# A change to a kernel

A Trainium2 kernel in raw Bass. Each change is traced through the code before it is run; then its result is given, and at the end why.

## The inputs

From the reference program:

~~~python
kernel_name = 'mk_perceiver_d1_seqx_r4_b5f116'
~~~

The reference program's inputs, by name, type and shape:

~~~text
x: float32 [2, 256, 256]
ctx_1024: float32 [2, 4096, 256]
mask_1x1xSxS2_bk0: bool [1, 1, 256, 4096]
L0_xattn_wq: float32 [256, 256]
L0_xattn_wk: float32 [256, 256]
L0_xattn_wv: float32 [256, 256]
L0_xattn_wo: float32 [256, 256]
L0_attn_Wq: float32 [256, 256]
L0_attn_bq: float32 [256]
L0_attn_Wk: float32 [256, 256]
L0_attn_bk: float32 [256]
L0_attn_Wv: float32 [256, 256]
L0_attn_bv: float32 [256]
L0_ffn_gate_w: float32 [256, 8]
L0_ffn_gate_up_w: float32 [8, 256, 1024]
L0_ffn_down_w: float32 [8, 512, 256]
~~~

## The kernel

This version passes the check below. Parts that the changes do not touch are left out, as marked.

~~~python
from contextlib import ExitStack
import concourse.bass as bass
from concourse import mybir
F32 = mybir.dt.float32
BF16 = mybir.dt.bfloat16
I32 = mybir.dt.int32
U8 = mybir.dt.uint8
ALU = mybir.AluOpType
ACT = mybir.ActivationFunctionType
AX = mybir.AxisListType.X
P = 128
B, Q, E, S = 2, 256, 256, 4096
H, D = 16, 16
NH = B * H
T = B * Q // P
KIN = E // P
CK = 512
NC = S // CK
KT = S // P
UNITS = 8
UK = S // UNITS
UT = UK // P
STEPS = NH * UNITS
GROUP = 16
NE, F = 8, 512
FT = F // P
PARTS = 3
STACK = 6 * D
ROWS = STACK + PARTS
LEAD_A = 14
LEAD_B = 3
DVE_UNITS = (1, 4, 6)
POOL_UNITS = tuple(u for u in range(UNITS) if u not in DVE_UNITS)
BIG = 3.0e38
EPS = 1e-5
SLOTS = 4
LOADS = 6
def perceiver_block(nc, x, ctx_in, mask_q, mask_k, wq, wk, wv, wo, sq, bq, sk, bk, sv, bv, gate_w, up_w, down_w, out):
    k_parts = nc.dram_tensor("k_parts", (PARTS, NH, D, S), BF16, kind="Internal").ap()
    q_parts = nc.dram_tensor("q_parts", (PARTS, NH, D, Q), BF16, kind="Internal").ap()
    with ExitStack() as ctx:
        def sb(name, shape, dt=F32):
            return ctx.enter_context(nc.sbuf_tensor(name, shape, dt))
        def sem(name):
            return ctx.enter_context(nc.semaphore(name))
        V = sb("V", [P, NH, KT, D])
        kst = sb("kst", [P, SLOTS, S], BF16)
        qst = sb("qst", [P, SLOTS, Q], BF16)
        mask_bias = sb("mask_bias", [P, Q // P, S], BF16)
        mask_keep = sb("mask_keep", [P, len(DVE_UNITS), UT, Q], BF16)
        mask_int = sb("mask_int", [P, len(POOL_UNITS), UT, Q], I32)
        probs = sb("probs", [P, 4, UT * Q])
        Vh = sb("Vh", [P, 2, KT, 32])
        unused = sb("unused", [P, 2, UK], BF16)
        xs = sb("xs", [P, T, E])
        xn = sb("xn", [P, T, E])
        xnT = sb("xnT", [P, KIN, B * Q])
        w_q = sb("w_q", [P, KIN, E])
        w_k = sb("w_k", [P, KIN, E])
        w_v = sb("w_v", [P, KIN, E])
        w_o = sb("w_o", [P, KIN, E])
        rest = sb("rest", [P, 2, CK])
# ... lines 63 to 65 left out
        neg_rest = sb("neg_rest", [P, 2, Q // P])
        any_kept = sb("any_kept", [P, NH, Q // P])
        oT = sb("oT", [P, 2, Q])
        O = sb("O", [P, NH, Q // P, D + 1])
        norm = sb("norm", [P, NH, Q // P])
        ident = sb("ident", [P, P])
        ident_bf = sb("ident_bf", [P, P], BF16)
        fold = sb("fold", [P, 32])
        stats = sb("stats", [P, T, 6])
# ... lines 75 to 91 left out
        qp = V_flat[:, half:2 * half].bitcast(BF16)[:, 0:PARTS * KIN * B * Q].rearrange(
            "p (a e t) -> p a e t", a=PARTS, e=KIN)
        raw = probs[:].rearrange("p a k -> p (a k)").bitcast(U8)
        raw_q = raw[:, 0:(Q // P) * S].rearrange("p (t k) -> p t k", t=Q // P)
        raw_k = raw[:, (Q // P) * S:(Q // P) * S + KT * Q].rearrange("p (k q) -> p k q", k=KT)
        up_sb = V_flat[:, 0:2 * KIN * 2 * F].rearrange("p (s a n) -> p s a n", s=2, a=KIN)
        down_sb = V_flat[:, 4096:4096 + 2 * FT * E].rearrange("p (s a n) -> p s a n", s=2, a=FT)
        at = half
        q2T = V_flat[:, at:at + 1024].rearrange("p (a t) -> p a t", a=KIN)
        k2T = V_flat[:, at + 1024:at + 2048].rearrange("p (a t) -> p a t", a=KIN)
        v2 = V_flat[:, at + 2048:at + 3072].rearrange("p (t e) -> p t e", t=T)
        hid = V_flat[:, at + 4096:at + 8192].rearrange("p (s f t) -> p s f t", s=2, f=FT)
        free2 = mask_bias[:].rearrange("p t k -> p (t k)").bitcast(F32)
        attn = free2[:, 0:1024].rearrange("p (t e) -> p t e", t=T)
# ... lines 106 to 110 left out
        ps_a = ctx.enter_context(nc.psum_tensor("ps_a", [P, 2, 512], F32))
        ps_b = ctx.enter_context(nc.psum_tensor("ps_b", [P, 2, 1024], F32))
        ps_v = ctx.enter_context(nc.psum_tensor("ps_v", [P, 512], F32))
        ps_m = ctx.enter_context(nc.psum_tensor("ps_m", [P, 512], F32))
        BANK = [ps_a[:, 0, :], ps_a[:, 1, :], ps_b[:, 0, 0:512], ps_b[:, 0, 512:1024],
                ps_b[:, 1, 0:512], ps_b[:, 1, 512:1024], ps_v[:, :], ps_m[:, :]]
        max_rows = ps_m[STACK:STACK + PARTS, 0:Q]
        o_cols = ps_m[:, Q:Q + 64].rearrange("p (t d) -> p t d", t=2)
        x_in, wq_in, wk_in, wv_in, wo_in, small_in = (sem(n) for n in ("x_in", "wq_in", "wk_in", "wv_in", "wo_in", "small_in"))
        mask_in, self_in, out_done = sem("mask_in"), sem("self_in"), sem("out_done")
        ctx_in_s = [sem(f"ctx_in{j}") for j in range(2)]
        k_out = [[sem(f"k_out{b}{e}") for e in range(2)] for b in range(B)]
        q_out = sem("q_out")
        stack_in = [sem(f"stack_in{j}") for j in range(SLOTS)]
        expert_in = [sem(f"expert_in{j}") for j in range(2)]
        pool_consts, dve_consts, consts, ones_set, dve_own = (sem(n) for n in ("pool_consts", "dve_consts", "consts", "ones_set", "dve_own"))
        var_ready, rstd_ready, xn_ready, xnT_ps, xnT_ready = (sem(n) for n in ("var_ready", "rstd_ready", "xn_ready", "xnT_ps", "xnT_ready"))
        masks_ready = sem("masks_ready")
        k_ps, kh_ready, km_ready, v_ps = (sem(n) for n in ("k_ps", "kh_ready", "km_ready", "v_ps"))
        k_rest = [sem(f"k_rest{j}") for j in range(2)]
        kl_ready = [sem(f"kl_ready{e}") for e in range(2)]
        v_stored = [sem(f"v_stored{j}") for j in range(2)]
        q_ps, q_high, q_split = sem("q_ps"), sem("q_high"), sem("q_split")
        a_ps, tiles_seen, a_max, chain, neg_ready, rows_ps, rows_ready = (sem(n) for n in ("a_ps", "tiles_seen", "a_max", "chain", "neg_ready", "rows_ps", "rows_ready"))
        b_ps, exp_done, pool_masked, dve_masked, pv_done, vh_ready = (sem(n) for n in ("b_ps", "exp_done", "pool_masked", "dve_masked", "pv_done", "vh_ready"))
        oT_ready, o_ps, o_stored = sem("oT_ready"), sem("o_ps"), sem("o_stored")
        attn_ready, aT_ps, aT_ready, wo_ps = (sem(n) for n in ("attn_ready", "aT_ps", "aT_ready", "wo_ps"))
        qk2_ps, qk2_ready, v2_ps, v2_ready = (sem(n) for n in ("qk2_ps", "qk2_ready", "v2_ps", "v2_ready"))
        s2_ps, s2_ready, p2_ready, p2T_ps, p2T_ready, o2_ps = (sem(n) for n in ("s2_ps", "s2_ready", "p2_ready", "p2T_ps", "p2T_ready", "o2_ps"))
        gate_ps, gate_sub, gate_exp = sem("gate_ps"), sem("gate_sub"), sem("gate_exp")
        up_ps, silu_ready, hid_ready, down_ps, summed = (sem(n) for n in ("up_ps", "silu_ready", "hid_ready", "down_ps", "summed"))
        block = ctx.enter_context(nc.Block())
        FIRST, LAST = UNITS, STEPS - 3 * UNITS
        def masked_by(s):
            own = [u for u in range(UNITS) if (u in DVE_UNITS) == (s % UNITS in DVE_UNITS)]
            return len(own), (s // UNITS) * len(own) + own.index(s % UNITS) + 1
        @block.sync
        def _(sp):
            for b in range(B):
                for e in range(2):
                    sp.sem_inc(k_out[b][e], 1)
            sp.dma_start(ctx_buf[:, 0], ctx_in[0]).then_inc(ctx_in_s[0], 16)
            sp.dma_start(w_k[:], wk).then_inc(wk_in, 16)
            sp.dma_start(w_v[:], wv).then_inc(wv_in, 16)
            sp.dma_start(ctx_buf[:, 1], ctx_in[1]).then_inc(ctx_in_s[1], 16)
            sp.dma_start(xs[:], x.rearrange("(t p) e -> p t e", p=P)).then_inc(x_in, 16)
            sp.dma_start(w_q[:], wq).then_inc(wq_in, 16)
            sp.dma_start(raw_q, mask_q.rearrange("(t p) k -> p t k", p=P)).then_inc(mask_in, 16)
            sp.dma_start(raw_k, mask_k.rearrange("(t p) q -> p t q", p=P)).then_inc(mask_in, 16)
            sp.dma_start(w_o[:], wo).then_inc(wo_in, 16)
            sp.dma_start(bias_qk[:, 0, :], bq).then_inc(small_in, 16)
# ... lines 162 to 164 left out
            def store_k(b, i, j):
                for e in range(2):
                    sp.wait_ge(kl_ready[e], i * 2 + (NC * b + j + 2))
                    rows = k_parts[:, b * H + e * 8:b * H + e * 8 + 8].rearrange("a h d k -> (h d) a k")
                    sp.dma_start(rows[:, :, bass.ds((i * 2 + j) * CK, CK)], kp[:, e]).then_inc(k_out[b][e], 16)
            def load_chunk(b, i, j):
                sp.wait_ge(v_ps, i * 4 + 2 * (NC * b + j + 1))
                sp.dma_start(ctx_buf[:, j], ctx_in[i * 2 + (NC * b + j + 2)]).then_inc(ctx_in_s[j], 16)
            def load_stacks(n, slot):
                sp.dma_start(kst[0:48, slot, :], k_parts[0:3, n]).then_inc(stack_in[slot], 16)
                sp.dma_start(kst[48:80, slot, :], k_parts[0:2, n]).then_inc(stack_in[slot], 16)
                sp.dma_start(kst[80:96, slot, :], k_parts[0, n]).then_inc(stack_in[slot], 16)
                sp.dma_start(qst[0:48, slot, :], q_parts[0:1, n].broadcast_to([3, D, Q])).then_inc(stack_in[slot], 16)
                sp.dma_start(qst[48:80, slot, :], q_parts[1:2, n].broadcast_to([2, D, Q])).then_inc(stack_in[slot], 16)
                sp.dma_start(qst[80:96, slot, :], q_parts[2, n]).then_inc(stack_in[slot], 16)
            with sp.Fori(0, NC // 2) as i:
                for j in range(2):
                    store_k(0, i, j)
                    load_chunk(0, i, j)
            for e in range(KIN):
                sp.wait_ge(q_split, e + 1)
                for a in range(PARTS):
                    to = q_parts[a].rearrange("(b h) d q -> (h d) b q", b=B)[e * P:(e + 1) * P]
                    sp.dma_start(to, qp[:, a, e, :].rearrange("p (b q) -> p b q", b=B)).then_inc(q_out, 16)
            sp.wait_ge(q_out, 16 * PARTS * KIN)
            for e in range(2):
# ... lines 191 to 200 left out
            for e in range(2):
                sp.wait_ge(k_out[1][e], 16 * NC + 1)
            for n in range(2, SLOTS):
                load_stacks(n, n)
            sp.dma_start(w_q[:], sq).then_inc(self_in, 16)
            sp.dma_start(w_k[:], sk).then_inc(self_in, 16)
            sp.dma_start(w_v[:], sv).then_inc(self_in, 16)
            with sp.Fori(0, NH // SLOTS - 1) as i:
                for slot in range(SLOTS):
                    n = sp.snap(i * SLOTS + (SLOTS + slot))
                    sp.wait_ge(b_ps, i * (SLOTS * UNITS) + (slot + 1) * UNITS)
                    load_stacks(n, slot)
            def load_expert(e, s):
                sp.dma_start(up_sb[:, s], up_w[e]).then_inc(expert_in[s], 16)
                sp.dma_start(down_sb[:, s], down_w[e].rearrange("(a p) n -> p a n", p=P)).then_inc(expert_in[s], 16)
            sp.wait_ge(vh_ready, H)
            for e in range(2):
                load_expert(e, e)
            with sp.Fori(0, NE // 2 - 1) as i:
                for s in range(2):
                    e = sp.snap(i * 2 + (s + 2))
                    sp.wait_ge(down_ps, i * (2 * T) + (s + 1) * T)
                    load_expert(e, s)
            sp.wait_ge(summed, NE * T + 1)
            sp.dma_start(out.rearrange("(t p) e -> p t e", p=P), xs[:]).then_inc(out_done, 16)
            sp.wait_ge(out_done, 16)
        @block.gpsimd
        def _(pool):
            for e in range(2):
                pool.sem_inc(kl_ready[e], 1)
            pool.memset(neg_half[:], -0.5).then_inc(pool_consts, 1)
            pool.memset(ident[:], 0.0).then_inc(pool_consts, 1)
            pool.memset(fold[:], 0.0).then_inc(pool_consts, 1)
            pool.memset(group_bias[:], 0.0).then_inc(pool_consts, 1)
            pool.wait_ge(pool_consts, 4)
            pool.affine_select(out=ident[:], in_=ident[:], compare_op=ALU.not_equal, fill=1.0, base=0,
                               pattern=[[-1, P]], channel_multiplier=1).then_inc(consts, 1)
            def rstds(n):
                pool.wait_ge(var_ready, n + 1)
                pool.tensor_tensor(rstd[:], var_eps[:], neg_half[:], ALU.pow).then_inc(rstd_ready, 1)
            rstds(0)
            for g in range(4):
                pool.affine_select(out=fold[:], in_=fold[:], compare_op=ALU.not_equal, fill=1.0, base=-32 * g,
                                   pattern=[[-1, 32]], channel_multiplier=1).then_inc(pool_consts, 1)
                pool.wait_ge(pool_consts, 5 + g)
            pool.affine_select(out=group_bias[:], in_=group_bias[:], compare_op=ALU.is_ge, fill=-BIG, base=0,
                               pattern=[[-GROUP, P // GROUP], [0, GROUP]], channel_multiplier=1).then_inc(pool_consts, 1)
            pool.wait_ge(pool_consts, 9)
            pool.affine_select(out=group_bias[:], in_=group_bias[:], compare_op=ALU.is_ge, fill=-BIG, base=GROUP - 1,
                               pattern=[[GROUP, P // GROUP], [0, GROUP]], channel_multiplier=-1).then_inc(consts, 1)
            pool.wait_ge(consts, 3)
            pool.memset(kst[STACK:ROWS, 0:2, :], 1.0).then_inc(ones_set, 1)
            pool.wait_ge(ones_set, 1)
            for b in range(B):
                with pool.Fori(0, NC // 2) as i:
                    for j in range(2):
                        for e in range(2):
                            pool.wait_ge(km_ready, i * 4 + (2 * NC * b + 2 * j + e + 1))
                            pool.tensor_tensor(kp[:, e, 2, :], rest[:, e, :], kp[:, e, 1, :],
                                               ALU.subtract).then_inc(kl_ready[e], 1)
            pool.wait_ge(v_ps, 2 * B * NC)
            for e in range(2):
                pool.wait_ge(k_out[1][e], 16 * NC + 1)
            pool.memset(kst[STACK:ROWS, 2:4, :], 1.0).then_inc(ones_set, 1)
            pool.wait_ge(ones_set, 2)
            pool.wait_ge(masks_ready, 2)
            with pool.Fori(0, NH) as n:
                for u in range(UNITS):
                    if u not in DVE_UNITS:
                        pool.wait_ge(exp_done, n * UNITS + (u + 1))
                        tile = probs[:, u % 4, :]
                        keep = mask_int[:, POOL_UNITS.index(u)].rearrange("p k q -> p (k q)")
                        pool.tensor_tensor(tile.bitcast(I32), tile.bitcast(I32), keep, ALU.mult).then_inc(pool_masked, 1)
            rstds(1)
            rstds(2)
        @block.scalar
        def _(act):
            act.wait_ge(consts, 1)
            act.activation(ident_bf[:], ident[:], ACT.Copy).then_inc(consts, 1)
            def split_k(b):
                with act.Fori(0, NC // 2) as i:
                    for j in range(2):
                        for e in range(2):
                            act.wait_ge(k_ps, i * 4 + (2 * NC * b + 2 * j + e + 1))
                            act.wait_ge(k_out[b][e], i * 32 + (16 * j + 1))
                            act.activation(kp[:, e, 0, :], BANK[2 * j + e], ACT.Copy).then_inc(kh_ready, 1)
                        for e in range(2):
                            act.wait_ge(k_rest[j], i * 2 + (NC * b + e + 2))
                            act.activation(kp[:, e, 1, :], rest[:, e, :], ACT.Copy).then_inc(km_ready, 1)
            split_k(0)
            def copy_xnT(n, first_bank):
                for t in range(T):
                    act.wait_ge(xnT_ps, T * n + t + 1)
                    act.activation(xnT[:, :, t * P:(t + 1) * P],
                                   BANK[first_bank + t][:, 0:E].rearrange("p (a q) -> p a q", a=KIN),
                                   ACT.Copy).then_inc(xnT_ready, 1)
# ... lines 297 to 305 left out
            def copy_vh(n, p):
                act.activation(Vh[:, p, :, 0:D], V[:, n], ACT.Copy).then_inc(vh_ready, 1)
            def exp_unit(base, g):
                act.wait_ge(b_ps, base + g + 1)
                if g >= 4:
                    act.wait_ge(pv_done, base + (g - 3))
                act.activation(probs[:, g % 4, :], ps_b[:, g % 2, :], ACT.Exp).then_inc(exp_done, 1)
            def copy_rows(base, n):
                act.wait_ge(rows_ps, base + n + 1)
                act.activation(qst[STACK:ROWS, n % SLOTS, :], max_rows, ACT.Copy).then_inc(rows_ready, 1)
            def copy_oT(base, n):
                act.wait_ge(pv_done, base * UNITS + UNITS * (n + 1))
                if n >= 2:
                    act.wait_ge(o_ps, base + (n - 1))
                act.activation(oT[:, n % 2, :], ps_v[:, 0:Q], ACT.Copy).then_inc(oT_ready, 1)
# ... lines 321 to 325 left out
            copy_rows(0, 0)
            for g in range(LEAD_B):
                exp_unit(0, g)
            def step(base, heads, s):
                if s % UNITS == 0 and s > 0:
                    copy_oT(heads, s // UNITS - 1)
                if s % UNITS == 4 and s // UNITS + 1 < NH:
                    copy_rows(heads, s // UNITS + 1)
                if s + LEAD_B < STEPS:
                    exp_unit(base, s + LEAD_B)
                if s % UNITS == 6 and s // UNITS + 1 < NH:
                    n = s // UNITS + 1
                    if n >= 2:
                        act.wait_ge(pv_done, base + UNITS * (n - 1))
                    copy_vh(heads + n, n % 2)
            for s in range(FIRST):
# ... lines 342 to 354 left out
            for m, to in enumerate((q2T, k2T)):
                for e in range(KIN):
                    act.wait_ge(qk2_ps, 2 * m + e + 1)
                    act.activation(to[:, e, :], BANK[4 + 2 * m + e], ACT.Identity,
                                   bias=bias_qk[:, m, e:e + 1]).then_inc(qk2_ready, 1)
            for t in range(T):
                act.wait_ge(s2_ready, t + 1)
# ... lines 362 to 369 left out
            def gates(base, e):
                for f in range(FT):
                    act.wait_ge(up_ps, base * FT + (FT * e + f + 1))
                    act.activation(silu[:, f % 2, :], BANK[2 * (f % 2)], ACT.Silu).then_inc(silu_ready, 1)
            gates(0, 0)
# ... lines 375 to 379 left out
        def _(dve):
            count = [0]
            def link(ins):
                count[0] += 1
                ins.then_inc(dve_own, 1)
                dve.wait_ge(dve_own, count[0])
            def mark(ins):
                count[0] += 1
                ins.then_inc(dve_own, 1)
            def layer_norm(n):
                for t in range(T):
                    mark(dve.bn_stats(stats[:, t, :], xs[:, t, :]))
                dve.wait_ge(dve_own, count[0])
                for t in range(T):
                    mark(dve.bn_aggr(mean_var[:, t, :], stats[:, t, :]))
                dve.wait_ge(dve_own, count[0])
                dve.tensor_scalar(var_eps[:], mean_var[:, :, 1], EPS, None, ALU.add).then_inc(var_ready, 1)
                dve.wait_ge(rstd_ready, n + 1)
                for t in range(T):
                    dve.tensor_scalar(xn[:, t, :], xs[:, t, :], mean_var[:, t, 0:1], rstd[:, t:t + 1],
                                      ALU.subtract, ALU.mult).then_inc(xn_ready, 1)
            for j in range(2):
                dve.sem_inc(k_rest[j], 1)
# ... lines 403 to 406 left out
            def store_kv(b):
                with dve.Fori(0, NC // 2) as i:
                    for j in range(2):
# ... lines 410 to 414 left out
                        for v in range(2):
                            dve.wait_ge(v_ps, i * 4 + (2 * NC * b + 2 * j + v + 1))
                            to = V[:, b * H:(b + 1) * H, bass.ds(i * 8 + (4 * j + 2 * v), 2), :]
                            dve.tensor_copy(to, BANK[4 + 2 * j + v].rearrange("p (k h d) -> p h k d", k=2, h=H)
                                            ).then_inc(v_stored[j], 1)
            store_kv(0)
            for e in range(KIN):
                dve.wait_ge(q_high, e + 1)
                dve.wait_ge(kl_ready[e], NC + 1)
                rest_q = rest[:, e, :]
                link(dve.scalar_tensor_tensor(rest_q, BANK[4 + e], float(D) ** -0.5, qp[:, 0, e, :],
                                              ALU.mult, ALU.subtract))
                link(dve.tensor_copy(qp[:, 1, e, :], rest_q))
                dve.tensor_tensor(qp[:, 2, e, :], rest_q, qp[:, 1, e, :], ALU.subtract).then_inc(q_split, 1)
            dve.wait_ge(mask_in, 32)
            for t in range(Q // P):
                ins = dve.tensor_scalar(mask_bias[:, t, :], raw_q[:, t, :], BIG, -BIG, ALU.mult, ALU.add)
            ins.then_inc(masks_ready, 1)
            for u in range(UNITS):
                to = mask_keep[:, DVE_UNITS.index(u)] if u in DVE_UNITS else mask_int[:, POOL_UNITS.index(u)]
                ins = dve.tensor_copy(to, raw_k[:, u * UT:(u + 1) * UT, :])
            ins.then_inc(masks_ready, 1)
            dve.memset(Vh[:], 0.0).then_inc(dve_consts, 1)
            dve.wait_ge(dve_consts, 1)
            dve.memset(Vh[:, :, :, D:D + 1], 1.0).then_inc(dve_consts, 1)
            for n in range(NE):
                ins = dve.memset(rank[:, n:n + 1], float(NE - n))
            mark(ins)
            mark(dve.memset(ones_row[:], 1.0))
            dve.wait_ge(q_out, 16 * PARTS * KIN)
            store_kv(1)
            def maxima(base, a):
                u, n = a % UNITS, a // UNITS
                for t in range(2):
                    dve.wait_ge(a_ps, base * 2 + (2 * a + t + 1))
                    dve.sem_inc(tiles_seen, 1)
                    dve.tensor_tensor_reduce(unused[:, t, :], ps_a[:, t, :], mask_bias[:, t, u * UK:(u + 1) * UK],
                                             1.0, -BIG, ALU.add, ALU.max,
                                             unit_max[:, n % 2, t, u:u + 1]).then_inc(a_max, 1)
            def negate_max(heads, n):
                p = n % 2
                dve.wait_ge(a_max, heads * 16 + 16 * (n + 1))
                dve.tensor_reduce(head_max[:, p, :], unit_max[:, p], AX, ALU.max).then_inc(chain, 1)
                dve.wait_ge(chain, heads * 4 + (4 * n + 1))
                dve.tensor_scalar(any_kept[:, heads + n, :], head_max[:, p, :], -1e38, None, ALU.is_gt)
                dve.tensor_scalar(neg_parts[:, p, :, 0], head_max[:, p, :], -1.0, None, ALU.mult).then_inc(chain, 1)
                dve.wait_ge(chain, heads * 4 + (4 * n + 2))
                dve.scalar_tensor_tensor(neg_rest[:, p, :], head_max[:, p, :], -1.0, neg_parts[:, p, :, 0],
                                         ALU.mult, ALU.subtract).then_inc(chain, 1)
                dve.wait_ge(chain, heads * 4 + (4 * n + 3))
                dve.tensor_copy(neg_parts[:, p, :, 1], neg_rest[:, p, :]).then_inc(chain, 1)
                dve.wait_ge(chain, heads * 4 + (4 * n + 4))
                dve.tensor_tensor(neg_parts[:, p, :, 2], neg_rest[:, p, :], neg_parts[:, p, :, 1],
                                  ALU.subtract).then_inc(neg_ready, 1)
            def mask_unit(base, g):
                u = g % UNITS
                if u in DVE_UNITS:
                    dve.wait_ge(exp_done, base + g + 1)
                    tile = probs[:, u % 4, :]
                    dve.scalar_tensor_tensor(
                        tile, tile, BIG, mask_keep[:, DVE_UNITS.index(u)].rearrange("p k q -> p (k q)"),
                        ALU.min, ALU.mult).then_inc(dve_masked, 1)
            def store_o(heads, n):
                dve.wait_ge(o_ps, heads + n + 1)
                dve.tensor_copy(O[:, heads + n, :, :], o_cols[:, :, 0:D + 1]).then_inc(o_stored, 1)
            for a in range(UNITS):
                maxima(0, a)
            negate_max(0, 0)
            for a in range(UNITS, LEAD_A):
                maxima(0, a)
            for g in range(LEAD_B - 1):
                mask_unit(0, g)
            def step(base, heads, s):
                if s + 2 < STEPS:
                    mask_unit(base, s + 2)
                if s + LEAD_A < STEPS:
                    maxima(base, s + LEAD_A)
                if s % UNITS == 1 and s // UNITS + 1 < NH:
                    negate_max(heads, s // UNITS + 1)
                if s % UNITS == 3 and s >= UNITS:
                    store_o(heads, s // UNITS - 1)
            for s in range(FIRST):
                step(0, 0, s)
            with dve.Fori(0, (LAST - FIRST) // (2 * UNITS)) as i:
                for s in range(FIRST, FIRST + 2 * UNITS):
                    step(i * (2 * UNITS), i * 2, s)
            for s in range(LAST, STEPS):
                step(0, 0, s)
            store_o(0, NH - 1)
            dve.wait_ge(o_stored, NH)
            link(dve.tensor_tensor(norm[:], O[:, :, :, D], any_kept[:], ALU.mult))
            link(dve.reciprocal(norm[:], norm[:]))
            link(dve.tensor_tensor(norm[:], norm[:], any_kept[:], ALU.mult))
            for b in range(B):
                for t in range(2):
                    dve.tensor_tensor(attn[:, 2 * b + t, :].rearrange("p (h d) -> p h d", h=H),
                                      O[:, b * H:(b + 1) * H, t, 0:D],
                                      norm[:, b * H:(b + 1) * H, t:t + 1].broadcast_to([P, H, D]),
                                      ALU.mult).then_inc(attn_ready, 1)
            for t in range(T):
                dve.wait_ge(wo_ps, t + 1)
                mark(dve.tensor_tensor(xs[:, t, :], xs[:, t, :], BANK[4 + t][:, 0:E], ALU.add))
            dve.wait_ge(dve_own, count[0])
            layer_norm(1)
# ... lines 519 to 523 left out
            for t in range(T):
                dve.wait_ge(s2_ps, t + 1)
                link(dve.tensor_tensor_reduce(s2[:, t, :], BANK[4 + t][:, 0:P], group_b, 1.0, -BIG,
                                              ALU.add, ALU.max, tk[:, 0, t:t + 1]))
                dve.tensor_scalar(tk[:, 1, t:t + 1], tk[:, 0, t:t + 1], -1.0, None, ALU.mult).then_inc(s2_ready, 1)
            dve.wait_ge(p2_ready, T)
            link(dve.reciprocal(tk[:, 3, :], tk[:, 2, :]))
            for t in range(T):
                dve.wait_ge(o2_ps, t + 1)
                mark(dve.scalar_tensor_tensor(xs[:, t, :], BANK[4 + t][:, 256:512], tk[:, 3, t:t + 1], xs[:, t, :],
                                              ALU.mult, ALU.add))
            dve.wait_ge(dve_own, count[0])
            layer_norm(2)
            def wide(col):
                return col.rearrange("p (t o) -> p t o", o=1).broadcast_to([P, T, NE])
            ranks = rank[:].rearrange("p (o n) -> p o n", o=1).broadcast_to([P, T, NE])
            logits = ps_m[:, 0:T * NE].rearrange("p (t n) -> p t n", t=T)
# ... lines 541 to 543 left out
            dve.wait_ge(gate_exp, 1)
            link(dve.tensor_reduce(tk[:, 5, :], lg[:, 1], AX, ALU.add))
            link(dve.reciprocal(tk[:, 5, :], tk[:, 5, :]))
            link(dve.tensor_tensor(lg[:, 2], lg[:, 1], wide(tk[:, 5, :]), ALU.mult))
            def pick(values, best, chosen):
                link(dve.tensor_reduce(tk[:, best, :], values, AX, ALU.max))
                link(dve.tensor_tensor(lg[:, 3], values, wide(tk[:, best, :]), ALU.is_equal))
                link(dve.tensor_tensor(lg[:, 3], lg[:, 3], ranks, ALU.mult))
                link(dve.tensor_reduce(tk[:, 4, :], lg[:, 3], AX, ALU.max))
                link(dve.tensor_tensor(chosen, lg[:, 3], wide(tk[:, 4, :]), ALU.is_equal))
# ... lines 554 to 561 left out
            def hidden(base, e):
                for f in range(FT):
                    dve.wait_ge(silu_ready, base * FT + (FT * e + f + 1))
                    dve.tensor_tensor(hid[:, e % 2, f, :], silu[:, f % 2, :], BANK[2 * (f % 2) + 1],
                                      ALU.mult).then_inc(hid_ready, 1)
            def add_expert(base, e):
                for t in range(T):
                    dve.wait_ge(down_ps, base * T + (T * e + t + 1))
                    dve.scalar_tensor_tensor(xs[:, t, :], BANK[4 + t][:, 0:E], wgt[:, base + e, t:t + 1],
                                             xs[:, t, :], ALU.mult, ALU.add).then_inc(summed, 1)
            hidden(0, 0)
            with dve.Fori(0, NE // 2 - 1) as i:
# ... lines 574 to 580 left out
        def _(pe):
            def transpose_xn(n, first_bank):
                for t in range(T):
                    pe.wait_ge(xn_ready, T * n + t + 1)
                    for a in range(KIN):
                        ins = pe.transpose(BANK[first_bank + t][:, a * P:(a + 1) * P], xn[:, t, a * P:(a + 1) * P],
                                           ident[:])
                    ins.then_inc(xnT_ps, 1)
# ... lines 589 to 624 left out
            def scores_for_max(base, a):
                n, u = a // UNITS, a % UNITS
                slot = n % SLOTS
                if u == 0:
                    pe.wait_ge(stack_in[slot], base * (16 * LOADS // (SLOTS * UNITS)) + 16 * LOADS * (n // SLOTS + 1))
                for t in range(2):
                    if a >= 1:
                        pe.wait_ge(a_max, base * 2 + (2 * a + t - 1))
                    pe.matmul(ps_a[:, t, :], qst[0:STACK, slot, t * P:(t + 1) * P],
                              kst[0:STACK, slot, u * UK:(u + 1) * UK], start=True, stop=True).then_inc(a_ps, 1)
            def turn_max(heads, n):
                pe.wait_ge(neg_ready, heads + n + 1)
                if n >= 2:
                    pe.wait_ge(o_stored, heads + (n - 1))
                for t in range(2):
                    ins = pe.matmul(ps_m[STACK:STACK + PARTS, t * P:(t + 1) * P], neg_parts[:, n % 2, t, 0:PARTS],
                                    ident_bf[:], start=True, stop=True)
                ins.then_inc(rows_ps, 1)
            def scores(base, heads, g):
                n, u = g // UNITS, g % UNITS
                slot = n % SLOTS
                if u == 0:
                    pe.wait_ge(rows_ready, heads + n + 1)
                if g >= 2:
                    pe.wait_ge(exp_done, base + (g - 1))
                for k in range(UT):
                    key = u * UK + k * P
                    ins = pe.matmul(ps_b[:, g % 2, k * Q:(k + 1) * Q], kst[0:ROWS, slot, key:key + P],
                                    qst[0:ROWS, slot, :], start=True, stop=True)
                ins.then_inc(b_ps, 1)
            def values(base, heads, g):
                n, u = g // UNITS, g % UNITS
                per_head, done = masked_by(g)
                pe.wait_ge(dve_masked if u in DVE_UNITS else pool_masked, heads * per_head + done)
                if u == 0:
                    pe.wait_ge(vh_ready, heads + n + 1)
                    if n >= 1:
                        pe.wait_ge(oT_ready, heads + n)
                for k in range(UT):
                    ins = pe.matmul(ps_v[32 * k:32 * k + 32, 0:Q], Vh[:, n % 2, u * UT + k, :],
                                    probs[:, g % 4, k * Q:(k + 1) * Q], start=(u == 0), stop=(u == UNITS - 1))
                ins.then_inc(pv_done, 1)
            def fold_o(heads, n):
                pe.wait_ge(oT_ready, heads + n + 1)
                for t in range(2):
                    ins = pe.matmul(o_cols[:, t, 0:D + 1], oT[:, n % 2, t * P:(t + 1) * P], fold[:, 0:D + 1],
                                    start=True, stop=True)
                ins.then_inc(o_ps, 1)
            for j in range(2):
# ... lines 674 to 681 left out
            for a in range(UNITS, LEAD_A):
                scores_for_max(0, a)
            for g in range(LEAD_B):
                scores(0, 0, g)
            def step(base, heads, s):
                n = s // UNITS
                if s + LEAD_A < STEPS:
                    scores_for_max(base, s + LEAD_A)
                if s % UNITS == 2 and s >= UNITS:
                    fold_o(heads, n - 1)
                if s % UNITS == 4 and n + 1 < NH:
                    turn_max(heads, n + 1)
                if s + LEAD_B < STEPS:
                    scores(base, heads, s + LEAD_B)
                values(base, heads, s)
            for s in range(FIRST):
                step(0, 0, s)
            body = SLOTS * UNITS
            with pe.Fori(0, (LAST - FIRST) // body) as i:
                for s in range(FIRST, FIRST + body):
                    step(i * body, i * SLOTS, s)
            for s in range(LAST, STEPS):
                step(0, 0, s)
            fold_o(0, NH - 1)
            pe.wait_ge(wo_in, 16)
            for t in range(T):
                pe.wait_ge(attn_ready, t + 1)
                for a in range(KIN):
                    ins = pe.transpose(BANK[t][:, a * P:(a + 1) * P], attn[:, t, a * P:(a + 1) * P], ident[:])
                ins.then_inc(aT_ps, 1)
            for t in range(T):
                pe.wait_ge(aT_ready, t + 1)
                for a in range(KIN):
                    ins = pe.matmul(BANK[4 + t][:, 0:E], aT[:, t, a * P:(a + 1) * P], w_o[:, a, :],
                                    start=(a == 0), stop=(a == KIN - 1))
                ins.then_inc(wo_ps, 1)
# ... lines 718 to 727 left out
            for t in range(T):
                for a in range(KIN):
                    pe.matmul(BANK[t][:, 0:E], xnT[:, a, t * P:(t + 1) * P], w_v[:, a, :], start=(a == 0), stop=False)
                pe.matmul(BANK[t][:, 0:E], ones_row[:], bias_v[:], start=False, stop=True).then_inc(v2_ps, 1)
            pe.wait_ge(qk2_ready, 2 * KIN)
            for t in range(T):
# ... lines 734 to 740 left out
                pe.transpose(BANK[t][:, 256:384], p2[:, t, :], ident[:]).then_inc(p2T_ps, 1)
            for t in range(T):
                pe.wait_ge(p2T_ready, t + 1)
                pe.matmul(BANK[4 + t][:, 256:512], p2T[:, t, :], v2[:, t, :], start=True, stop=True).then_inc(o2_ps, 1)
            transpose_xn(2, 0)
            pe.wait_ge(xnT_ready, 3 * T)
            for t in range(T):
                for a in range(KIN):
                    ins = pe.matmul(ps_m[:, t * NE:(t + 1) * NE], xnT[:, a, t * P:(t + 1) * P], w_g[:, a, :],
                                    start=(a == 0), stop=(a == KIN - 1))
            ins.then_inc(gate_ps, 1)
            def up(base, e):
                pe.wait_ge(expert_in[e % 2], base * 16 + 32 * (e // 2 + 1))
                for f in range(FT):
                    if e or f >= 2:
                        pe.wait_ge(hid_ready, base * FT + (FT * e + f - 1))
                    for m in range(2):
                        for a in range(KIN):
                            col = m * F + f * P
                            ins = pe.matmul(BANK[2 * (f % 2) + m], up_sb[:, e % 2, a, col:col + P], xnT[:, a, :],
                                            start=(a == 0), stop=(a == KIN - 1))
                    ins.then_inc(up_ps, 1)
            def down(base, e):
                pe.wait_ge(hid_ready, base * FT + FT * (e + 1))
                pe.wait_ge(summed, base * T + (T * e + 1))
                for t in range(T):
                    for f in range(FT):
                        ins = pe.matmul(BANK[4 + t][:, 0:E], hid[:, e % 2, f, t * P:(t + 1) * P],
                                        down_sb[:, e % 2, f, :], start=(f == 0), stop=(f == FT - 1))
                    ins.then_inc(down_ps, 1)
            up(0, 0)
            pe.wait_ge(gate_sub, 1)
            with pe.Fori(0, NE // 2 - 1) as i:
                for j in range(2):
                    up(i * 2, j + 1)
                    down(i * 2, j)
            up(0, NE - 1)
            down(0, NE - 2)
            down(0, NE - 1)
def kernel(x, ctx_1024, mask_1x1xSxS2_bk0, L0_xattn_wq, L0_xattn_wk, L0_xattn_wv, L0_xattn_wo, L0_attn_Wq,
# ... lines 781 to 785 left out
    def turned(w):
        return np.asarray(w).T.reshape(KIN, P, E).transpose(1, 0, 2)
    mask = np.asarray(mask_1x1xSxS2_bk0).reshape(Q, S)
    chunks = np.asarray(ctx_1024).reshape(B * NC, CK, KIN, P).transpose(0, 3, 2, 1)
    ups = np.asarray(L0_ffn_gate_up_w).reshape(NE, KIN, P, 2 * F).transpose(0, 2, 1, 3)
    arrays = {
# ... lines 792 to 794 left out
        "sv": turned(L0_attn_Wv), "bv": L0_attn_bv,
        "gate_w": L0_ffn_gate_w, "up_w": ups, "down_w": L0_ffn_down_w,
    }
    arrays = {name: np.ascontiguousarray(a) for name, a in arrays.items()}
    nc = bacc.Bacc("TRN2", target_bir_lowering=False, num_devices=1)
    args = {name: nc.dram_tensor(name, a.shape, mybir.dt.from_np(a.dtype), kind="ExternalInput").ap()
            for name, a in arrays.items()}
    out = nc.dram_tensor("out", (B * Q, E), F32, kind="ExternalOutput").ap()
    perceiver_block(nc, out=out, **args)
    got = run_bass_kernel_spmd(nc, [arrays], core_ids=[0])
    return got.results[0]["out"].reshape(B, Q, E)
~~~

## The check

Each version is built for the chip and then run in the instruction-level simulator with its race detector on. The run must end, and the outputs must be finite and agree with the reference within bounds. A version can fail by a data race, a semaphore race, a deadlock, NaN or inf, wrong values, a read of memory that it has not written, or a refusal by the build. The simulator fills memory that was never written with NaN and refuses most reads of bytes that still belong to an earlier tile. The race detector takes semaphore waits and drains, with what follows from them, as order. Queue order serves between TensorE's matmuls and transposes, except in the row-tile case below; on another engine it does not order a compute instruction's write after an earlier compute instruction's read, whatever the distance. It also counts as data races, when nothing orders them, two engines on one PSUM bank and 32-partition quadrant, reads included; two matmuls from different row tiles of one tiling mode into one bank and quadrant; and two Pool instructions in which different Q7 cores both read or both write the same 16 partitions, the cores being counted from each operand's start partition. A wait on an engine's compute instruction covers its earlier compute instructions. Most reads of SBUF or PSUM bytes last written under another tensor's name are refused, padding included.

## Change 1, to the kernel above

~~~diff
--- before.py
+++ after.py
@@ -29,8 +29,8 @@
 ROWS = STACK + PARTS
 LEAD_A = 14
 LEAD_B = 3
-DVE_UNITS = (1, 4, 6)
-POOL_UNITS = tuple(u for u in range(UNITS) if u not in DVE_UNITS)
+PE_UNITS = (1, 4, 6)
+POOL_UNITS = tuple(u for u in range(UNITS) if u not in PE_UNITS)
 BIG = 3.0e38
 EPS = 1e-5
 SLOTS = 4
@@ -47,7 +47,7 @@
         kst = sb("kst", [P, SLOTS, S], BF16)
         qst = sb("qst", [P, SLOTS, Q], BF16)
         mask_bias = sb("mask_bias", [P, Q // P, S], BF16)
-        mask_keep = sb("mask_keep", [P, len(DVE_UNITS), UT, Q], BF16)
+        mask_turned = sb("mask_turned", [P, len(PE_UNITS), UT, Q], BF16)
         mask_int = sb("mask_int", [P, len(POOL_UNITS), UT, Q], I32)
         probs = sb("probs", [P, 4, UT * Q])
         Vh = sb("Vh", [P, 2, KT, 32])
@@ -122,7 +122,8 @@
         k_out = [[sem(f"k_out{b}{e}") for e in range(2)] for b in range(B)]
         q_out = sem("q_out")
         stack_in = [sem(f"stack_in{j}") for j in range(SLOTS)]
-        expert_in = [sem(f"expert_in{j}") for j in range(2)]
+        up_in = [sem(f"up_in{j}") for j in range(2)]
+        down_in = [sem(f"down_in{j}") for j in range(2)]
         pool_consts, dve_consts, consts, ones_set, dve_own = (sem(n) for n in ("pool_consts", "dve_consts", "consts", "ones_set", "dve_own"))
         var_ready, rstd_ready, xn_ready, xnT_ps, xnT_ready = (sem(n) for n in ("var_ready", "rstd_ready", "xn_ready", "xnT_ps", "xnT_ready"))
         masks_ready = sem("masks_ready")
@@ -132,7 +133,7 @@
         v_stored = [sem(f"v_stored{j}") for j in range(2)]
         q_ps, q_high, q_split = sem("q_ps"), sem("q_high"), sem("q_split")
         a_ps, tiles_seen, a_max, chain, neg_ready, rows_ps, rows_ready = (sem(n) for n in ("a_ps", "tiles_seen", "a_max", "chain", "neg_ready", "rows_ps", "rows_ready"))
-        b_ps, exp_done, pool_masked, dve_masked, pv_done, vh_ready = (sem(n) for n in ("b_ps", "exp_done", "pool_masked", "dve_masked", "pv_done", "vh_ready"))
+        b_ps, exp_done, pool_masked, pv_done, vh_ready = (sem(n) for n in ("b_ps", "exp_done", "pool_masked", "pv_done", "vh_ready"))
         oT_ready, o_ps, o_stored = sem("oT_ready"), sem("o_ps"), sem("o_stored")
         attn_ready, aT_ps, aT_ready, wo_ps = (sem(n) for n in ("attn_ready", "aT_ps", "aT_ready", "wo_ps"))
         qk2_ps, qk2_ready, v2_ps, v2_ready = (sem(n) for n in ("qk2_ps", "qk2_ready", "v2_ps", "v2_ready"))
@@ -141,9 +142,6 @@
         up_ps, silu_ready, hid_ready, down_ps, summed = (sem(n) for n in ("up_ps", "silu_ready", "hid_ready", "down_ps", "summed"))
         block = ctx.enter_context(nc.Block())
         FIRST, LAST = UNITS, STEPS - 3 * UNITS
-        def masked_by(s):
-            own = [u for u in range(UNITS) if (u in DVE_UNITS) == (s % UNITS in DVE_UNITS)]
-            return len(own), (s // UNITS) * len(own) + own.index(s % UNITS) + 1
         @block.sync
         def _(sp):
             for b in range(B):
@@ -210,17 +208,21 @@
                     n = sp.snap(i * SLOTS + (SLOTS + slot))
                     sp.wait_ge(b_ps, i * (SLOTS * UNITS) + (slot + 1) * UNITS)
                     load_stacks(n, slot)
-            def load_expert(e, s):
-                sp.dma_start(up_sb[:, s], up_w[e]).then_inc(expert_in[s], 16)
-                sp.dma_start(down_sb[:, s], down_w[e].rearrange("(a p) n -> p a n", p=P)).then_inc(expert_in[s], 16)
+            def load_up(e, s):
+                sp.dma_start(up_sb[:, s], up_w[e]).then_inc(up_in[s], 16)
+            def load_down(e, s):
+                sp.dma_start(down_sb[:, s], down_w[e].rearrange("(a p) n -> p a n", p=P)).then_inc(down_in[s], 16)
             sp.wait_ge(vh_ready, H)
             for e in range(2):
-                load_expert(e, e)
+                load_up(e, e)
+                load_down(e, e)
             with sp.Fori(0, NE // 2 - 1) as i:
                 for s in range(2):
                     e = sp.snap(i * 2 + (s + 2))
+                    sp.wait_ge(up_ps, i * (2 * FT) + (s + 1) * FT)
+                    load_up(e, s)
                     sp.wait_ge(down_ps, i * (2 * T) + (s + 1) * T)
-                    load_expert(e, s)
+                    load_down(e, s)
             sp.wait_ge(summed, NE * T + 1)
             sp.dma_start(out.rearrange("(t p) e -> p t e", p=P), xs[:]).then_inc(out_done, 16)
             sp.wait_ge(out_done, 16)
@@ -266,7 +268,7 @@
             pool.wait_ge(masks_ready, 2)
             with pool.Fori(0, NH) as n:
                 for u in range(UNITS):
-                    if u not in DVE_UNITS:
+                    if u in POOL_UNITS:
                         pool.wait_ge(exp_done, n * UNITS + (u + 1))
                         tile = probs[:, u % 4, :]
                         keep = mask_int[:, POOL_UNITS.index(u)].rearrange("p k q -> p (k q)")
@@ -431,8 +433,11 @@
                 ins = dve.tensor_scalar(mask_bias[:, t, :], raw_q[:, t, :], BIG, -BIG, ALU.mult, ALU.add)
             ins.then_inc(masks_ready, 1)
             for u in range(UNITS):
-                to = mask_keep[:, DVE_UNITS.index(u)] if u in DVE_UNITS else mask_int[:, POOL_UNITS.index(u)]
-                ins = dve.tensor_copy(to, raw_k[:, u * UT:(u + 1) * UT, :])
+                keys = raw_k[:, u * UT:(u + 1) * UT, :]
+                if u in PE_UNITS:
+                    ins = dve.tensor_scalar(mask_turned[:, PE_UNITS.index(u)], keys, BIG, -BIG, ALU.mult, ALU.add)
+                else:
+                    ins = dve.tensor_copy(mask_int[:, POOL_UNITS.index(u)], keys)
             ins.then_inc(masks_ready, 1)
             dve.memset(Vh[:], 0.0).then_inc(dve_consts, 1)
             dve.wait_ge(dve_consts, 1)
@@ -466,14 +471,6 @@
                 dve.wait_ge(chain, heads * 4 + (4 * n + 4))
                 dve.tensor_tensor(neg_parts[:, p, :, 2], neg_rest[:, p, :], neg_parts[:, p, :, 1],
                                   ALU.subtract).then_inc(neg_ready, 1)
-            def mask_unit(base, g):
-                u = g % UNITS
-                if u in DVE_UNITS:
-                    dve.wait_ge(exp_done, base + g + 1)
-                    tile = probs[:, u % 4, :]
-                    dve.scalar_tensor_tensor(
-                        tile, tile, BIG, mask_keep[:, DVE_UNITS.index(u)].rearrange("p k q -> p (k q)"),
-                        ALU.min, ALU.mult).then_inc(dve_masked, 1)
             def store_o(heads, n):
                 dve.wait_ge(o_ps, heads + n + 1)
                 dve.tensor_copy(O[:, heads + n, :, :], o_cols[:, :, 0:D + 1]).then_inc(o_stored, 1)
@@ -482,11 +479,7 @@
             negate_max(0, 0)
             for a in range(UNITS, LEAD_A):
                 maxima(0, a)
-            for g in range(LEAD_B - 1):
-                mask_unit(0, g)
             def step(base, heads, s):
-                if s + 2 < STEPS:
-                    mask_unit(base, s + 2)
                 if s + LEAD_A < STEPS:
                     maxima(base, s + LEAD_A)
                 if s % UNITS == 1 and s // UNITS + 1 < NH:
@@ -647,15 +640,24 @@
                     pe.wait_ge(rows_ready, heads + n + 1)
                 if g >= 2:
                     pe.wait_ge(exp_done, base + (g - 1))
+                if u in PE_UNITS:
+                    bias = mask_turned[:, PE_UNITS.index(u)].rearrange("p k q -> p (k q)")
+                    for c in range(2):
+                        pe.matmul(ps_b[:, g % 2, c * 512:(c + 1) * 512], ident_bf[:],
+                                  bias[:, c * 512:(c + 1) * 512], start=True, stop=False, skip_group_check=True)
                 for k in range(UT):
                     key = u * UK + k * P
                     ins = pe.matmul(ps_b[:, g % 2, k * Q:(k + 1) * Q], kst[0:ROWS, slot, key:key + P],
-                                    qst[0:ROWS, slot, :], start=True, stop=True)
+                                    qst[0:ROWS, slot, :], start=u not in PE_UNITS, stop=True,
+                                    skip_group_check=u in PE_UNITS)
                 ins.then_inc(b_ps, 1)
             def values(base, heads, g):
                 n, u = g // UNITS, g % UNITS
-                per_head, done = masked_by(g)
-                pe.wait_ge(dve_masked if u in DVE_UNITS else pool_masked, heads * per_head + done)
+                if u in POOL_UNITS:
+                    masked = n * len(POOL_UNITS) + POOL_UNITS.index(u) + 1
+                    pe.wait_ge(pool_masked, heads * len(POOL_UNITS) + masked)
+                else:
+                    pe.wait_ge(exp_done, base + (g + 1))
                 if u == 0:
                     pe.wait_ge(vh_ready, heads + n + 1)
                     if n >= 1:
@@ -750,7 +752,7 @@
                                     start=(a == 0), stop=(a == KIN - 1))
             ins.then_inc(gate_ps, 1)
             def up(base, e):
-                pe.wait_ge(expert_in[e % 2], base * 16 + 32 * (e // 2 + 1))
+                pe.wait_ge(up_in[e % 2], base * 8 + 16 * (e // 2 + 1))
                 for f in range(FT):
                     if e or f >= 2:
                         pe.wait_ge(hid_ready, base * FT + (FT * e + f - 1))
@@ -762,6 +764,7 @@
                     ins.then_inc(up_ps, 1)
             def down(base, e):
                 pe.wait_ge(hid_ready, base * FT + FT * (e + 1))
+                pe.wait_ge(down_in[e % 2], base * 8 + 16 * (e // 2 + 1))
                 pe.wait_ge(summed, base * T + (T * e + 1))
                 for t in range(T):
                     for f in range(FT):
~~~

### Trace

1. Hunks in order.
 - `DVE_UNITS` becomes `PE_UNITS = (1, 4, 6)`. Pool units stay 0, 2, 3, 5, 7.
 - `mask_keep` becomes `mask_turned`, same shape and BF16.
 - `expert_in[2]` becomes `up_in[2]` and `down_in[2]`; `dve_masked` and `masked_by` go.
 - SP: `load_expert` splits into `load_up`, gated by `up_ps`, and `load_down`, gated by `down_ps`.
 - Pool: the condition reads `u in POOL_UNITS`.
 - DVE: `mask_turned` is filled with `keys*BIG - BIG`; `mask_unit` and its `exp_done` waits go.
 - PE `scores`: two bias matmuls into `ps_b[:, g % 2]`, then score matmuls with `start=False` for PE units.
 - PE `values`: waits on `pool_masked` or `exp_done`.
 - PE `up` and `down`: waits on `up_in` and `down_in`.

2. Shapes of the bias matmul. UK = 512, UT = 4, so the view of `mask_turned` is [128, 1024]. Stationary `ident_bf` is [128, 128] BF16, moving is [128, 512] BF16, and the output is 512 fp32 columns, one 2 KiB bank. `c = 0` fills the bank holding k = 0, 1 and `c = 1` the bank holding k = 2, 3. Partition is the key within its tile and column is k*256+q, the layout of `raw_k` and of the score output. Operands are SBUF in, PSUM out. Legal.

3. Does accumulation hold when four score matmuls share two banks? Unit 1: the bias matmul for `c = 0` clears and then sets bits over all 512 columns and 128 partitions; `c = 1` does so in the other bank. Then k = 0 adds to columns 0:256 and k = 1 to 256:512, neither with `start`. The Trainium skill's PSUM page says that a matmul without the first flag adds where the bit is set, and that a first flag clears a bank's bits. No second clear occurs between bias and scores, so every tile keeps its bias. `stop=True` on k = 0 before k = 1 has no hardware effect on the bits by that page, and `skip_group_check` is set on all six. In pool units each k still starts its own columns and never adds. The score matmuls use 99 rows from partition 0 and the bias uses 128; both need all four row groups, so they form one row tile and queue order serves.

4. Values. A kept key gives 1*BIG - BIG = 0, so its score is unchanged. A dropped key gives -3e38, which in bf16 is 226/128 * 2^127, about -3.004e38, below FLT_MAX. Identity products with the other keys are zeros times finite numbers. Adding the score minus the maximum keeps about -3.004e38, and Exp gives 0. Could it overflow? The negated maximum is normally small. For a query with nothing kept, `tensor_tensor_reduce` yields about -3e38 because the reduction starts from -BIG, so the negated rows add +3e38; the sum is about -4e35 and Exp gives 0. No positive overflow arises, which also covers the missing `min` with BIG. The normaliser for such a row was 0 before, from masked sums of zero, and again is `norm * any_kept` = 0; nothing in that path moves.

5. Who writes `mask_turned` before PE reads it at g = 1? DVE writes it before `maxima(0, 0)` and `negate_max(0, 0)`. `scores(0, 0, 0)` waits `rows_ready >= 1`, from ACT after `rows_ps`, from `turn_max`, which waits `neg_ready >= 1`. That DVE instruction follows the mask writes, and a wait covers earlier ones. `ident_bf` is already consumed by `turn_max` on PE. The DVE tensor_scalar from U8 to BF16 has the form that fills `mask_bias`. Its reads of `raw_k` in `probs` precede the first Exp through the same chain.

6. Could a bias matmul land in a bank that ACT still reads? It stands after `pe.wait_ge(exp_done, base + (g - 1))`. At g = 4, `exp_done >= 3` means Exp of g = 2, the same half, is finished. In the loop with base 32 and g = 12, `exp_done >= 43` covers global unit 42, while unit 44 is written. At g = 1 there is no such wait, but it stands behind the g = 0 rows chain exactly where the first score matmul stood; `store_kv`'s and the q phase's reads of these banks precede `copy_rows` on ACT and the negated maxima on DVE, and that chain passes both.

7. `values` counts. Unit 0 of head 0: 0*5+0+1 = 1; unit 7 of head 0: 5. In the loop, heads = 4, n = 1, u = 3: 20 + 5 + 3 = 28, and Pool has done five heads (25) plus three. Last unit 255: 31*5+5 = 160 = 32*5. PE unit 12 with base 32 waits `exp_done >= 45`, unit 44 complete. `probs` slot reuse: Exp of g waits `pv_done >= g - 3`, so values of g - 4 are finished, and those had waited for Pool where Pool wrote. Closed.

8. The DVE waits removed with `mask_unit`. Which DVE hazards leaned on them?
 - `unused` and `unit_max`: `maxima` waits `a_ps`, whose matmul waited `a_max` for the previous unit, tying each write to earlier DVE work.
 - `neg_parts[:, p]`: `negate_max(m+1)` runs at s = 8m+1 after `maxima` has waited on unit 8m+15; PE read the same half in `turn_max(m-1)` at step 8(m-2)+4, far earlier, so that wait covers it.
 - Bank of `ps_m`: ACT reads `max_rows` in quadrant 3 and DVE reads `o_cols` over all partitions. `turn_max(n)` waits for `store_o(n-2)`. `fold_o(n-1)` comes at step 8n+2, after `scores` of unit 8n at step 8n-3 waited `rows_ready`. So `store_o(n-1)` follows the ACT read. None used `exp_done`.
 - Attention output in `mask_bias`: DVE waits `o_stored >= NH` first, past every `maxima`.

9. After the loop, transposes write BANK[0..3], including `ps_b[:, 0]`, last read by Exp of 254. PE's values of 255 waited `pool_masked >= 160`, which Pool reached after `exp_done >= 256`. Ordered.

10. Expert loads. FT = 4, T = 4. i = 0, s = 0: `up_ps >= 4` means up of expert 0 is complete, then `load_up(2, 0)`. i = 1, s = 1: 8 + 8 = 16, experts 0..3 complete, then expert 5 into slot 1. i = 2, s = 1: 24, expert 5 complete, then expert 7. `down_ps` thresholds are 4, 16, 24 likewise. The up and down regions are floats 0:4096 and 4096:6144 of `V_flat`, disjoint.

11. PE thresholds. `up(0, 0)`: 16. Loop i, j = 0: `up_in[1] >= 16i+16`, expert 2i+1, its (i+1)th load. j = 1: `up_in[0] >= 16i+32`, expert 2i+2. `up(0, 7)`: 64 after four loads of slot 1. `down(2i, j)`: `down_in[j] >= 16i+16`; experts 6 and 7 wait 64. Can two loads mix on one semaphore? The second `up_in[0]` load follows `up_ps >= 4`, which follows PE's wait for 16. `down_in` has the same shape. Only PE increments `up_ps`, in order.

12. Is there a cycle? PE runs up1, down0, up2, down1, up3, down2. SP issues up2 after up0, down2 after down0, up3 after up1, down3 after down1. up3 needs SP past `down_ps >= 4` and `up_ps >= 8`, both earlier on PE. up4 needs SP past `down_ps >= 8`, which down1 gave. No cycle. Semaphores grow by one in total.

13. Weighing. The riskiest new access is PE's accumulation onto the bias in shared banks; the two full-bank starts followed by non-start matmuls close it, and `neg_ready` with `rows_ready` closes the read of `mask_turned`. Split loads close on their counts. The remaining doubt is the builder's handling of `skip_group_check` and lines left out. The forecast is a pass.

Verdict before the run: it passes the check (chance of passing: 86 in 100).

### Result

The version failed with a data race.

~~~text
PsumBankConflict: PSUM bank conflict (core 0): PE WRITE(ps_m) and the earlier DVE READ(ps_m) both use PSUM bank 7, partitions 0-31, and nothing orders them: the earlier instruction is DVE instruction #1351 and engine PE is only synchronized with DVE instructions through #1350.
Prior Instruction I-1849 : DVE TensorCopy wait:S[o_ps]>=31 out=[dt.float32@O_set+1020:[[1088, 128], [1, 34]]] in=[dt.float32@ps_m_set+256:[[512, 128], [32, 2], [1, 17]]]  update:S[o_stored]++1
Current Instruction I-3538 :  PE Matmult wait:S[oT_ready]>=32 out=[dt.float32@ps_m_set+256:[[512, 128], [1, 17]]] in=[dt.float32@fold_set:[[32, 128], [1, 17]], dt.float32@oT_set+256:[[512, 128], [1, 128]]] start_tensor_calc=True stop_tensor_calc=True tile_size=(128, 128) tile_position=(0, 0) 
~~~

## Trying a fix

The message sets PE's `fold_o(0, NH - 1)`, write of `o_cols`, against DVE's `store_o` of head 30, the read waiting `o_ps` >= 31; PE knows DVE only through #1350, and the read is #1351. DVE issues it at step 251. Before the change, `mask_unit` of unit 254 followed at step 252, and `values` waited for it on `dve_masked`. Removing `mask_unit` and that wait took the order away. The last `maxima` and `negate_max` are at step 241, and `turn_max(31)` waits only `o_stored` >= 30. PE must wait for 31 before the final fold. Earlier folds need nothing: for heads 1 to 29, `scores_for_max` at step 8n+10 waits on `maxima` of DVE step 8n+9, past `store_o(n-1)` at 8n+3; head 30 has `turn_max(31)`.

~~~diff
--- before.py
+++ after.py
@@ -705,4 +705,5 @@
             for s in range(LAST, STEPS):
                 step(0, 0, s)
+            pe.wait_ge(o_stored, NH - 1)
             fold_o(0, NH - 1)
             pe.wait_ge(wo_in, 16)
~~~

The count 31 is reached exactly by `store_o` of heads 0 to 30, so the wait covers the named read. That store needs only `o_ps` >= 31, given by `fold_o` at step 250, so no cycle arises. Increment 32 follows the final fold and hence the wait. No memory or semaphore is added. The remaining risk is a second hidden fault, most likely in the expert loads or left-out lines; their printed counts hold. Chance of passing: 90 in 100.

The patched version passed the check.

The run confirms the cure, though the patched version was not run on a chip: `store_o` of head 30 is now ordered before the final fold. What is given up is overlap between these two only, and nothing of the change. One reason in the try is wrong: "for heads 1 to 29". At step 242, head 29, `if s + LEAD_A < STEPS` fails; `scores_for_max` at step 241 covers that fold, by DVE step 240 against the store at 235.

## Why change 1 failed

The checker's rule, two engines unordered on one PSUM bank and quadrant, is also the chip's by the Trainium skill's PSUM page: overlap raises `PSUM_COLLISION` and corrupts reads. A late store would also read head 31's sums. The gap of several PE steps may hide it. Before the change the lines were protected by accident, through a wait meant for `probs`; `exp_done`, which replaced it, is an ACT signal that says nothing about the store.

The trace in hindsight. Step 8 went wrong. It set out to list the hazards that leaned on `mask_unit`, wrote "`turn_max(n)` waits for `store_o(n-2)`", and ended "None used `exp_done`". The formula was never tried past the last head, where `if s % UNITS == 4 and n + 1 < NH` stops `turn_max` at 31.

It also looked at the DVE waits removed with `mask_unit`. The lost order was the PE wait on `dve_masked` in `values`, whose replacement step 7 checked only for counts and `probs`.

Step 9 went past the loop but took up the transposes and skipped `fold_o(0, NH - 1)`, which stands before them. Setting that fold beside `o_stored >= 30` and DVE's `if s % UNITS == 3 and s >= UNITS` would have shown one store uncovered. Step 13 then named the bias accumulation as the riskiest access.

Step 4 also says that the normaliser of a query with nothing kept is 0. The code takes `reciprocal` of 0 and then multiplies by `any_kept` = 0, and nothing printed shows that this gives 0 and not NaN; the change does not touch that path.

The counts of steps 7, 10 and 11 hold.

To carry over. When a change moves an engine's work elsewhere and drops the wait on it, list every earlier instruction of that engine which the wait also covered, and test each reuse of PSUM or SBUF that it guarded, at the last iteration too, where guarded calls such as `turn_max` no longer occur.
